# A change to a kernel

A Trainium2 kernel in raw Bass. Each change is traced through the code before it is run; then its result is given, and at the end why.

## The inputs

From the reference program:

~~~python
kernel_name = 'mk_adj_preln_d1_adj_r2_9f0a53'
_drawn_inputs = setup_inputs
def setup_inputs(seed: int=0):
    np.random.seed(seed)
    _w = jnp.asarray
    def _rec_inputs():
        import jax
        import jax.numpy as jnp
        _gk = jax.random.key(seed)
        x = -0.0002928 + 1 * jax.random.normal(jax.random.fold_in(_gk, 1), (64, 128, 128), jnp.float32)
        _w = (1.0 + jnp.arange(128, dtype=jnp.float32)) ** (-0.5)
        _w = _w / _w.mean()
        _pij = jnp.clip(0.03125 * _w[:, None] * _w[None, :], 0.0, 1.0)
        _a = jax.random.uniform(jax.random.fold_in(_gk, 2), (64, 128, 128)) < _pij
        adj = _a.astype(jnp.int32)
        return (x, adj)
    x, adj = _rec_inputs()
    def _L0_gnn_setup():
        import jax, jax.numpy as jnp
        import numpy as np
        OUT = 128
        NUM_LAYERS = 3
        def _gru_cell(inp, h, w_ih, w_hh, b_ih, b_hh):
            gi = inp @ w_ih.T + b_ih
            gh = h @ w_hh.T + b_hh
            i_r, i_z, i_n = jnp.split(gi, 3, axis=-1)
            h_r, h_z, h_n = jnp.split(gh, 3, axis=-1)
            r = jax.nn.sigmoid(i_r + h_r)
            z = jax.nn.sigmoid(i_z + h_z)
            n = jnp.tanh(i_n + r * h_n)
            return (1.0 - z) * n + z * h
        key = jax.random.key(seed)
        ks = jax.random.split(key, 8)
        B, N, D = (32, 256, 128)
        x = jax.random.normal(ks[0], (B, N, D), dtype=jnp.float32)
        adj = jax.random.randint(ks[1], (B, N, N), 0, 2, dtype=jnp.int32)
        s = 1.0 / np.sqrt(OUT)
        weight = jax.random.uniform(ks[2], (NUM_LAYERS, OUT, OUT), jnp.float32, -s, s)
        w_ih = jax.random.uniform(ks[3], (3 * OUT, OUT), jnp.float32, -s, s)
        w_hh = jax.random.uniform(ks[4], (3 * OUT, OUT), jnp.float32, -s, s)
        b_ih = jax.random.uniform(ks[5], (3 * OUT,), jnp.float32, -s, s)
        b_hh = jax.random.uniform(ks[6], (3 * OUT,), jnp.float32, -s, s)
        return {'x': x, 'adj': adj, 'weight': weight, 'w_ih': w_ih, 'w_hh': w_hh, 'b_ih': b_ih, 'b_hh': b_hh}
    _L0_gnn_all = _L0_gnn_setup()
    _L0_gnn_in = {k: v for k, v in _L0_gnn_all.items() if k in ('weight', 'w_ih', 'w_hh', 'b_ih', 'b_hh')}
    del _L0_gnn_all
    return {'x': x, 'adj': adj, 'L0_gnn_weight': _L0_gnn_in['weight'], 'L0_gnn_w_ih': _L0_gnn_in['w_ih'], 'L0_gnn_w_hh': _L0_gnn_in['w_hh'], 'L0_gnn_b_ih': _L0_gnn_in['b_ih'], 'L0_gnn_b_hh': _L0_gnn_in['b_hh']}
def setup_inputs(seed=0):
    import zlib
    import numpy as np
    out = dict(_drawn_inputs(seed))
    spreads = {}
    factors = {}
    for name, (base, spread) in spreads.items():
        noise = np.random.default_rng([zlib.crc32(name.encode()), seed]).standard_normal(out[name].shape)
        drawn = base * np.exp(spread * noise) if base else spread * noise
        out[name] = jnp.asarray(drawn.astype(out[name].dtype))
    for name, factor in factors.items():
        out[name] = (out[name] * factor).astype(out[name].dtype)
    return out
~~~

## The kernel

This version passes the check below. Lines that stand in the diff are not repeated here, as marked.

~~~python
from contextlib import ExitStack
import concourse.bass as bass
from concourse import mybir
F32 = mybir.dt.float32
F16 = mybir.dt.float16
I32 = mybir.dt.int32
ALU = mybir.AluOpType
ACT = mybir.ActivationFunctionType
AX_X = mybir.AxisListType.X
P = 128
GPG = 4
N = GPG * P
LAYERS = 3
R, Z, NN = range(3)
GATES = 3
WHH = LAYERS
SLOTS_W = LAYERS + 1
EPS = 1e-5
H_SCALE = 2.0 ** 11
# ... lines 20 to 78 stand in the diff
        def psum(name):
            return ctx.enter_context(nc.psum_tensor(name, [P, N], F32))
        def sem(name):
            return ctx.enter_context(nc.semaphore(name))
        ps_r, ps_z, ps_hn = psum("ps_r"), psum("ps_z"), psum("ps_hn")
        ps_in = [psum("ps_in0"), psum("ps_in1")]
        ps_u, ps_turn, ps_turn0 = psum("ps_u"), psum("ps_turn"), psum("ps_turn0")
        def halves(bank):
            return bank[:, :].bitcast(F16).rearrange("p (c n) -> p c n", c=2)
        x_all = sb("x_all", [P, graphs * P], F32)
        adj_int = sb("adj_int", [P, graphs * P], I32)
        adj_one = sb("adj_one", [P, graphs * P], F16)
        ident = sb("ident", [P, P], F32)
        ident16 = sb("ident16", [P, P], F16)
        ident_out = sb("ident_out", [P, P], F16)
        wih_rows = sb("wih_rows", [P, GATES, P], F32)
        wl_rows = sb("wl_rows", [P, LAYERS, P], F32)
        wih_t = sb("wih_t", [P, GATES, P], F32)
        wl_t = sb("wl_t", [P, LAYERS, P], F32)
        w_rows = sb("w_rows", [P, GATES, SLOTS_W, P], F32)
        w_hi = sb("w_hi", [P, GATES, SLOTS_W, P], F16)
        w_lo = sb("w_lo", [P, GATES, SLOTS_W, P], F16)
        bias_rows = sb("bias_rows", [2 * GATES, P], F32)
        biases = sb("biases", [P, 2 * GATES], F32)
        bias_ih, bias_hh = biases[:, 0:GATES], biases[:, GATES:2 * GATES]
        w_top = sb("w_top", [P, GATES], F32)
        w_scale = sb("w_scale", [P, GATES], F32)
        back_scale = sb("back_scale", [P, GATES], F32)
        gate_bias = sb("gate_bias", [P, GATES], F32)
# ... lines 108 to 121 stand in the diff
        rn_sb = sb("rn_sb", [P, N], F32)
# ... lines 123 to 128 stand in the diff
        s_rows, s_const, s_wturn, s_whi, s_wlo = (
            sem("s_rows"), sem("s_const"), sem("s_wturn"), sem("s_whi"), sem("s_wlo"))
        s_bn, s_mom, s_var, s_inv, s_normed, s_one = (
            sem("s_bn"), sem("s_mom"), sem("s_var"), sem("s_inv"), sem("s_normed"), sem("s_one"))
        s_hi0, s_nodes0, s_turn0, s_state16_0, s_state0 = (
            sem("s_hi0"), sem("s_nodes0"), sem("s_turn0"), sem("s_state16_0"), sem("s_state0"))
        s_agg, s_uhi, s_ulo = sem("s_agg"), sem("s_uhi"), sem("s_ulo")
        s_pr, s_pn, s_pz = sem("s_pr"), sem("s_pn"), sem("s_pz")
        s_r, s_z, s_rn, s_nsum, s_tanh = sem("s_r"), sem("s_z"), sem("s_rn"), sem("s_nsum"), sem("s_tanh")
        s_diff, s_step, s_state, s_hi, s_lo = (
            sem("s_diff"), sem("s_step"), sem("s_state"), sem("s_hi"), sem("s_lo"))
        s_turn = sem("s_turn")
        s_taken = [None] + [sem(f"s_taken{l}") for l in range(1, LAYERS + 1)]
        block = ctx.enter_context(nc.Block())
        def wait_before(eng, s, value):
# ... lines 144 to 156 stand in the diff
        def _(sp):
# ... lines 158 to 186 stand in the diff
                wh, wl = w_hi[:, gate, slot, :], w_lo[:, gate, slot, :]
                pe.matmul(bank[:, :], wh, hi, start=first, stop=False)
# ... lines 189 to 206 stand in the diff
                        m = pe.transpose(bank[:, s * P:(s + 1) * P], w_rows[:, g, s, :], ident[:, :])
                    m.then_inc(s_wturn, 1)
# ... lines 209 to 233 stand in the diff
                product(ps_z, Z, WHH, hi, lo, True, False)
            def input_part(it):
                hi, lo, s = u16[:, 0, :], u16[:, 1, :], it.layer - 1
# ... lines 237 to 287 stand in the diff
                    act.wait_ge(s_prod, g + 1)
                    act.activation(w_rows[:, g, 0:LAYERS, :].rearrange("p l d -> p (l d)"), bank[:, 0:LAYERS * P],
                                   ACT.Copy, scale=1.0 / U_SCALE).then_inc(s_rows, 1)
                for g, bank in enumerate((ps_r, ps_z, ps_u)):
                    act.wait_ge(s_wturn, g + 1)
                    act.activation(w_hi[:, g, :, :].rearrange("p s e -> p (s e)"), bank[:, :],
                                   ACT.Copy).then_inc(s_whi, 1)
                act.wait_ge(s_const, 3)
# ... lines 296 to 302 stand in the diff
                wait_before(act, s_rn, it.n)
                act.activation(r_sb[:, :], ps_r[:, :], ACT.Sigmoid,
# ... lines 305 to 311 stand in the diff
                act.wait_ge(s_agg, it.n + 1)
# ... lines 313 to 360 stand in the diff
                dve.memset(half_neg[:, :], -0.5).then_inc(s_ident16, 1)
# ... lines 362 to 371 stand in the diff
                                      AX_X, ALU.max, apply_absolute_value=True).then_inc(s_scale, 1)
                dve.wait_ge(s_scale, GATES)
                dve.tensor_scalar(w_top[:, :], w_top[:, :], 2.0 ** -60, 2.0 ** 60, ALU.max, ALU.min).then_inc(s_scale, 1)
                dve.wait_ge(s_scale, GATES + 1)
                top_bits = w_top[:, :].bitcast(I32)
                dve.tensor_scalar(top_bits, top_bits, EXPONENT_BITS, None, ALU.bitwise_and).then_inc(s_scale, 1)
                dve.wait_ge(s_scale, GATES + 2)
                dve.reciprocal(w_scale[:, :], w_top[:, :]).then_inc(s_scale, 1)
                dve.tensor_scalar(back_scale[:, :], w_top[:, :], 1.0 / (W_TOP * H_SCALE), None, ALU.mult).then_inc(s_scale, 1)
                dve.wait_ge(s_scale, GATES + 4)
# ... lines 382 to 391 stand in the diff
                dve.tensor_scalar(bhn_scaled[:, :], bias_hh[:, NN:NN + 1], w_scale[:, NN:NN + 1], W_TOP * H_SCALE,
                                  ALU.mult, ALU.mult).then_inc(s_const, 1)
# ... lines 394 to 424 stand in the diff
                dve.scalar_tensor_tensor(out=u16[:, 1, :], in0=ps_u[:, :], scalar=U_SCALE, in1=u16[:, 0, :],
                                         op0=ALU.mult, op1=ALU.subtract).then_inc(s_ulo, 1)
            def n_sum(it):
                dve.wait_ge(s_r, it.n + 1)
                dve.scalar_tensor_tensor(out=rn_sb[:, :], in0=ps_hn[:, :], scalar=bhn_scaled[:, :], in1=r_sb[:, :],
# ... lines 430 to 493 stand in the diff
                pool.memset(ident[:, :], 0.0).then_inc(s_zero, 1)
# ... lines 495 to 533 stand in the diff
    from concourse.bass_utils import run_bass_kernel_spmd
    nc = bacc.Bacc("TRN2", target_bir_lowering=False, num_devices=1)
    names = ["x", "adj", "L0_gnn_weight", "L0_gnn_w_ih", "L0_gnn_w_hh", "L0_gnn_b_ih", "L0_gnn_b_hh"]
    arrays, args = {}, []
    for name in names:
        a = np.ascontiguousarray(inputs[name])
        arrays[f"in_{name}"] = a
        args.append(nc.dram_tensor(f"in_{name}", a.shape, mybir.dt.from_np(a.dtype), kind="ExternalInput").ap())
    shape = inputs["x"].shape
    args.append(nc.dram_tensor("out_h", shape, F32, kind="ExternalOutput").ap())
    build(nc, *args)
    done = run_bass_kernel_spmd(nc, [arrays], core_ids=[0])
    return done.results[0]["out_h"]
~~~

## The check

Each version is built for the chip and then run in the instruction-level simulator with its race detector on. The run must end, and the outputs must be finite and agree with the reference within bounds. A version can fail by a data race, a semaphore race, a deadlock, NaN or inf, wrong values, a read of memory that it has not written, or a refusal by the build. The simulator fills memory that was never written with NaN and refuses most reads of bytes that still belong to an earlier tile.

## Change 1, to the kernel above

~~~diff
--- before.py
+++ after.py
@@ -20,59 +20,32 @@
 U_SCALE = 2.0 ** -6
 W_TOP = 2.0 ** 13
 EXPONENT_BITS = 0x7F800000
-POS = 2 * LAYERS
+BATCH = 4
+ITEMS = LAYERS * BATCH
+LAG = 3
+STATS_AT = {3: 0, 5: 1, 8: 2, 11: 3}
+NORM_AT = {4: 0, 6: 1, 9: 2, 12: 3}
+SPLIT_AT = {5: 0, 7: 1, 10: 2, 13: 3}
+TURN0_AT = {6: 0, 8: 1, 11: 2, 14: 3}
 class Item:
-    def __init__(self, n, k, layer, ab):
-        self.n, self.layer, self.ab = n, layer, ab
-        self.pair = k - layer
-        self.group = 2 * self.pair + ab
+    def __init__(self, q, m):
+        self.n = q * ITEMS + m
+        self.layer = m % ITEMS // BATCH + 1
+        self.j = m % BATCH
+        self.group = (q + m // ITEMS) * BATCH + self.j
+        self.parity = m % 2
 class Step:
-    def __init__(self, pos, item, back, early, early_before):
-        self.pos, self.item, self.back = pos, item, back
-        self.early, self.early_before = early, early_before
-def slot_items(t, pairs):
-    return [(l, ab) for l in (3, 2, 1) for ab in (0, 1) if 0 <= t - l < pairs]
-def slot_steps(t, k, pairs):
-    first = sum(len(slot_items(s, pairs)) for s in range(t))
-    base = first if isinstance(k, int) else k * POS - (t * POS - first)
-    order = [(s, l, ab) for s in range(max(t - 3, 0), t + 1) for l, ab in slot_items(s, pairs)]
-    here = len(order) - len(slot_items(t, pairs))
-    n_of = {item: i - here for i, item in enumerate(order)}
-    def item(i):
-        if not 0 <= i < len(order):
-            return None
-        s, l, ab = order[i]
-        return Item(base + (i - here), k + (s - t), l, ab)
-    def early(i):
-        if not 0 <= i < len(order):
-            return False
-        s, l, ab = order[i]
-        return l > 1 and n_of.get((s - 1, l - 1, ab), -99) == i - here - 2
-    steps = []
-    for pos in range(POS):
-        l, ab = 3 - pos // 2, pos % 2
-        i = order.index((t, l, ab)) if (t, l, ab) in order else None
-        if i is None:
-            steps.append(Step(pos, None, [None] * 4, False, False))
-        else:
-            steps.append(Step(pos, item(i), [item(i - j) for j in range(4)], early(i), early(i - 1)))
-    return steps
-def drain_steps(t, pairs):
-    order = [(t, l, ab) for l, ab in slot_items(t, pairs)]
-    total = sum(len(slot_items(s, pairs)) for s in range(t + 1))
-    last = [Item(total - len(order) + i, t, l, ab) for i, (_, l, ab) in enumerate(order)]
-    for j in range(1, 4):
-        back = [None] * 4
-        for b in range(j, 4):
-            if 0 <= len(last) - 1 + j - b < len(last):
-                back[b] = last[len(last) - 1 + j - b]
-        yield Step(None, None, back, True, True)
+    def __init__(self, q, m, first=0, last=None):
+        def item(i):
+            return Item(q, i) if i >= first and (last is None or i <= last) else None
+        self.m = m
+        self.item = item(m)
+        self.back = [item(m - i) for i in range(LAG + 1)]
+        self.turned_before = item(m - LAG - 1)
 def build(nc, x, adj, weight, w_ih, w_hh, b_ih, b_hh, out):
     graphs = x.shape[0]
     groups = graphs // GPG
-    pairs = groups // 2
-    steady = range(LAYERS, pairs)
-    last_slot = pairs + LAYERS - 1
+    batches = groups // BATCH
     with ExitStack() as ctx:
         def sb(name, shape, dt):
             return ctx.enter_context(nc.sbuf_tensor(name, shape, dt))
@@ -108,14 +81,14 @@
         neg_scale = sb("neg_scale", [P, 1], F32)
         bhn_scaled = sb("bhn_scaled", [P, 1], F32)
         half_neg = sb("half_neg", [P, GPG], F32)
-        stats = sb("stats", [P, 2, GPG, 6], F32)
-        moments = sb("moments", [P, 2, GPG, 2], F32)
-        var_eps = sb("var_eps", [P, 2, GPG], F32)
-        inv_std = sb("inv_std", [P, 2, GPG], F32)
-        normed = sb("normed", [P, 2, N], F32)
-        state = sb("state", [P, LAYERS + 1, 2, N], F32)
-        state16 = sb("state16", [P, LAYERS + 1, 2, 2, N], F16)
-        nodes16 = sb("nodes16", [P, LAYERS, 2, 2, N], F16)
+        stats = sb("stats", [P, BATCH, GPG, 6], F32)
+        moments = sb("moments", [P, BATCH, GPG, 2], F32)
+        var_eps = sb("var_eps", [P, BATCH, GPG], F32)
+        inv_std = sb("inv_std", [P, BATCH, GPG], F32)
+        normed = sb("normed", [P, BATCH, N], F32)
+        state = sb("state", [P, 2, BATCH, N], F32)
+        state16 = sb("state16", [P, 2, BATCH, 2, N], F16)
+        nodes16 = sb("nodes16", [P, 2, BATCH, 2, N], F16)
         u16 = sb("u16", [P, 2, N], F16)
         r_sb = sb("r_sb", [P, N], F32)
         z_sb = sb("z_sb", [P, 2, N], F32)
@@ -123,6 +96,8 @@
         diff = sb("diff", [P, 2, N], F32)
         step_sb = sb("step_sb", [P, N], F32)
         s_w, s_x, s_adj, s_store = sem("s_w"), sem("s_x"), sem("s_adj"), sem("s_store")
+        s_x_first = [sem(f"s_x_first{j}") for j in range(BATCH)]
+        s_adj_first = [sem(f"s_adj_first{j}") for j in range(BATCH)]
         s_zero, s_ident, s_ident16, s_scale, s_bias = (
             sem("s_zero"), sem("s_ident"), sem("s_ident16"), sem("s_scale"), sem("s_bias"))
         s_wt, s_wt_sb, s_prod = sem("s_wt"), sem("s_wt_sb"), sem("s_prod")
@@ -144,13 +119,14 @@
             if isinstance(value, int) and value <= 0:
                 return
             eng.wait_ge(s, value)
-        def slots(eng, slot):
-            for t in range(steady.start):
-                slot(t, t)
-            with eng.Fori(steady.start, steady.stop) as k:
-                slot(steady.start, k)
-            for t in range(steady.stop, last_slot + 1):
-                slot(t, t)
+        def run(eng, step):
+            for m in range(LAG):
+                step(Step(0, m), 0, False)
+            with eng.Fori(0, batches - 1) as q:
+                for m in range(LAG, ITEMS + LAG):
+                    step(Step(q, m), q, True)
+            for m in range(LAG, ITEMS + LAG):
+                step(Step(batches - 1, m, last=ITEMS - 1), batches - 1, False)
         def group_columns(group):
             return bass.ds(group * N, N)
         @block.sync
@@ -158,29 +134,35 @@
             x_src = x.rearrange("g n d -> n g d")
             adj_src = adj.rearrange("g s t -> s g t")
             out_dst = out.rearrange("g n d -> n g d")
-            pair_graphs = 2 * GPG
-            def load(k):
-                first = k * pair_graphs if isinstance(k, int) else sp.snap(k * pair_graphs)
-                cols = bass.ds(first * P, 2 * N)
-                src = bass.ds(first, pair_graphs)
-                wait_before(sp, s_x, k * 16)
-                wait_before(sp, s_adj, k * 16)
-                sp.dma_start(x_all[:, cols].rearrange("p (g d) -> p g d", d=P), x_src[:, src, :]).then_inc(s_x, 16)
-                if isinstance(k, int):
+            for j in range(BATCH):
+                cols, src = slice(j * N, (j + 1) * N), slice(j * GPG, (j + 1) * GPG)
+                sp.dma_start(x_all[:, cols].rearrange("p (g d) -> p g d", d=P), x_src[:, src, :]).then_inc(s_x_first[j], 16)
+                if j == 0:
                     sp.dma_start(wih_rows[:, :, :], w_ih.rearrange("(g e) f -> e g f", e=P)).then_inc(s_w, 16)
                     sp.dma_start(wl_rows[:, :, :], weight.rearrange("l d f -> d l f")).then_inc(s_w, 16)
-                    sp.dma_start(w_rows[:, :, WHH, :], w_hh.rearrange("(g e) f -> e g f", e=P)).then_inc(s_w, 16)
                     sp.dma_start(bias_rows[0:GATES, :], b_ih.rearrange("(g e) -> g e", e=P)).then_inc(s_w, 16)
                     sp.dma_start(bias_rows[GATES:2 * GATES, :], b_hh.rearrange("(g e) -> g e", e=P)).then_inc(s_w, 16)
+                    sp.dma_start(w_rows[:, :, WHH, :], w_hh.rearrange("(g e) f -> e g f", e=P)).then_inc(s_w, 16)
+                sp.dma_start(adj_int[:, cols].rearrange("p (g d) -> p g d", d=P), adj_src[:, src, :]).then_inc(s_adj_first[j], 16)
+            first_pair = BATCH // 2
+            def load(pair):
+                first = pair * (2 * GPG) if isinstance(pair, int) else sp.snap(pair * (2 * GPG))
+                cols, src = bass.ds(first * P, 2 * N), bass.ds(first, 2 * GPG)
+                if not isinstance(pair, int):
+                    sp.wait_ge(s_x, (pair - first_pair) * 16)
+                    sp.wait_ge(s_adj, (pair - first_pair) * 16)
+                sp.dma_start(x_all[:, cols].rearrange("p (g d) -> p g d", d=P), x_src[:, src, :]).then_inc(s_x, 16)
                 sp.dma_start(adj_int[:, cols].rearrange("p (g d) -> p g d", d=P), adj_src[:, src, :]).then_inc(s_adj, 16)
-            load(0)
-            with sp.Fori(1, pairs) as k:
-                load(k)
+            load(first_pair)
+            with sp.Fori(first_pair + 1, groups // 2) as pair:
+                load(pair)
             with sp.Fori(0, groups) as g:
                 sp.wait_ge(s_taken[LAYERS], g + 1)
                 sp.dma_start(out_dst[:, bass.ds(g * GPG, GPG), :],
                              x_all[:, group_columns(g)].rearrange("p (g d) -> p g d", d=P)).then_inc(s_store, 16)
             sp.wait_ge(s_store, groups * 16)
+        def source(it):
+            return 0 if it.layer == 1 else 1
         @block.tensor
         def _(pe):
             def product(bank, gate, slot, hi, lo, first, last):
@@ -189,18 +171,20 @@
                 pe.matmul(bank[:, :], wh, lo, start=False, stop=False)
                 return pe.matmul(bank[:, :], wl, hi, start=False, stop=last)
             def setup():
+                pe.wait_ge(s_ident, 1)
                 pe.wait_ge(s_w, 5 * 16)
-                pe.wait_ge(s_ident, 1)
+                for l in range(LAYERS):
+                    pe.transpose(ps_z[:, l * P:(l + 1) * P], wl_rows[:, l, :], ident[:, :])
+                m = pe.transpose(ps_u[:, 0:2 * GATES], bias_rows[:, :], ident[0:2 * GATES, 0:2 * GATES])
+                m.then_inc(s_wt, 1)
                 for g in range(GATES):
-                    pe.transpose(ps_r[:, g * P:(g + 1) * P], wih_rows[:, g, :], ident[:, :])
-                for l in range(LAYERS):
-                    m = pe.transpose(ps_z[:, l * P:(l + 1) * P], wl_rows[:, l, :], ident[:, :])
-                m = pe.transpose(ps_u[:, 0:2 * GATES], bias_rows[:, :], ident[0:2 * GATES, 0:2 * GATES])
+                    m = pe.transpose(ps_r[:, g * P:(g + 1) * P], wih_rows[:, g, :], ident[:, :])
                 m.then_inc(s_wt, 1)
                 pe.wait_ge(s_wt_sb, 2)
                 for g, bank in enumerate((ps_hn, ps_in[0], ps_in[1])):
                     pe.matmul(bank[:, 0:LAYERS * P], wih_t[:, g, :], wl_t[:, :, :].rearrange("p l d -> p (l d)"),
                               start=True, stop=True).then_inc(s_prod, 1)
+                pe.wait_ge(s_bias, 1)
                 for g, bank in enumerate((ps_r, ps_z, ps_u)):
                     pe.wait_ge(s_rows, GATES + 1 + g)
                     for s in range(SLOTS_W):
@@ -209,25 +193,26 @@
                 pe.wait_ge(s_wlo, GATES)
                 pe.wait_ge(s_ident16, 3)
             def aggregate(it):
-                l, ab = it.layer, it.ab
-                if l == 1:
+                if it.layer == 1:
                     pe.wait_ge(s_nodes0, it.group + 1)
                     pe.wait_ge(s_one, it.group + 1)
                 else:
-                    pe.wait_ge(s_taken[l - 1], it.group + 1)
+                    pe.wait_ge(s_taken[it.layer - 1], it.group + 1)
                 wait_before(pe, s_ulo, it.n)
                 for b in range(GPG):
                     cols = slice(b * P, (b + 1) * P)
                     a = adj_one[:, bass.ds(it.group * N + b * P, P)]
-                    pe.matmul(ps_u[:, cols], nodes16[:, l - 1, ab, 0, cols], a, start=True, stop=False)
-                    m = pe.matmul(ps_u[:, cols], nodes16[:, l - 1, ab, 1, cols], a, start=False, stop=True)
+                    pe.matmul(ps_u[:, cols], nodes16[:, source(it), it.j, 0, cols], a, start=True, stop=False)
+                    m = pe.matmul(ps_u[:, cols], nodes16[:, source(it), it.j, 1, cols], a, start=False, stop=True)
                 m.then_inc(s_agg, 1)
-            def hidden_part(it):
-                hi, lo = (state16[:, it.layer - 1, it.ab, c, :] for c in (0, 1))
+            def hidden_part_r(it):
+                hi, lo = (state16[:, source(it), it.j, c, :] for c in (0, 1))
                 if it.layer == 1:
                     pe.wait_ge(s_state16_0, it.group + 1)
                 wait_before(pe, s_r, it.n)
                 product(ps_r, R, WHH, hi, lo, True, False)
+            def hidden_part(it):
+                hi, lo = (state16[:, source(it), it.j, c, :] for c in (0, 1))
                 wait_before(pe, s_rn, it.n)
                 product(ps_hn, NN, WHH, hi, lo, True, True)
                 wait_before(pe, s_z, it.n)
@@ -237,51 +222,56 @@
                 pe.wait_ge(s_ulo, it.n + 1)
                 product(ps_r, R, s, hi, lo, False, True).then_inc(s_pr, 1)
                 wait_before(pe, s_diff, it.n - 1)
-                product(ps_in[parity(it)], NN, s, hi, lo, True, True).then_inc(s_pn, 1)
+                product(ps_in[it.parity], NN, s, hi, lo, True, True).then_inc(s_pn, 1)
                 product(ps_z, Z, s, hi, lo, False, True).then_inc(s_pz, 1)
-            def turn(it, before):
-                l, ab = it.layer, it.ab
+            def turn(it, st):
                 pe.wait_ge(s_lo, it.n + 1)
+                before = st.turned_before
                 if before is not None:
                     pe.wait_ge(s_taken[before.layer], before.group + 1)
+                else:
+                    pe.wait_ge(s_rn, st.item.n)
                 for b in range(GPG):
                     cols = slice(b * P, (b + 1) * P)
                     for c in (0, 1):
-                        part = state16[:, l, ab, c, cols]
-                        if l < LAYERS:
+                        part = state16[:, 1, it.j, c, cols]
+                        if it.layer < LAYERS:
                             m = pe.transpose(halves(ps_turn)[:, c, cols], part, ident16[:, :])
                         else:
                             m = pe.matmul(ps_turn[:, cols], part, ident_out[:, :], start=(c == 0), stop=(c == 1))
                 m.then_inc(s_turn, 1)
-            def turn_normed(group, ab):
+            def turn_normed(group, j):
                 pe.wait_ge(s_nodes0, group + 1)
                 wait_before(pe, s_state16_0, group)
                 for b in range(GPG):
                     cols = slice(b * P, (b + 1) * P)
                     for c in (0, 1):
-                        m = pe.transpose(halves(ps_turn0)[:, c, cols], nodes16[:, 0, ab, c, cols], ident16[:, :])
+                        m = pe.transpose(halves(ps_turn0)[:, c, cols], nodes16[:, 0, j, c, cols], ident16[:, :])
                 m.then_inc(s_turn0, 1)
-            def slot(t, k):
-                for st in slot_steps(t, k, pairs):
-                    if st.item is not None:
-                        if st.early and st.back[2] is not None:
-                            turn(st.back[2], st.back[3])
-                        aggregate(st.item)
-                        hidden_part(st.item)
-                        input_part(st.item)
-                        if not st.early and st.back[2] is not None:
-                            turn(st.back[2], st.back[3])
-                    if st.pos in (1, 2) and 0 <= t - 1 < pairs:
-                        turn_normed(2 * (k - 1) + st.pos - 1, st.pos - 1)
+            def step(st, q, prepare):
+                it, b3 = st.item, st.back[3]
+                if it is not None:
+                    aggregate(it)
+                    hidden_part_r(it)
+                if b3 is not None:
+                    turn(b3, st)
+                if it is not None:
+                    hidden_part(it)
+                if prepare and st.m in TURN0_AT:
+                    turn_normed((q + 1) * BATCH + TURN0_AT[st.m], TURN0_AT[st.m])
+                elif isinstance(q, int) and q == 0 and st.m < LAG:
+                    turn_normed(st.m + 1, st.m + 1)
+                if it is not None:
+                    input_part(it)
             setup()
-            slots(pe, slot)
-            for st in drain_steps(last_slot, pairs):
-                if st.back[2] is not None:
-                    turn(st.back[2], st.back[3])
+            turn_normed(0, 0)
+            run(pe, step)
         @block.scalar
         def _(act):
             def setup():
-                act.wait_ge(s_wt, 1)
+                act.wait_ge(s_ident16, 1)
+                act.activation(r_sb[:, 0:1], half_neg[:, 0:1], ACT.Sigmoid)
+                act.wait_ge(s_wt, 2)
                 act.activation(wih_t[:, :, :].rearrange("p g e -> p (g e)"), ps_r[:, 0:GATES * P],
                                ACT.Copy).then_inc(s_wt_sb, 1)
                 for g, bank in enumerate((ps_hn, ps_in[0], ps_in[1])):
@@ -296,7 +286,7 @@
             def gate_z(it):
                 act.wait_ge(s_pz, it.n + 1)
                 wait_before(act, s_step, it.n - 1)
-                act.activation(z_sb[:, parity(it), :], ps_z[:, :], ACT.Sigmoid,
+                act.activation(z_sb[:, it.parity, :], ps_z[:, :], ACT.Sigmoid,
                                bias=gate_bias[:, Z:Z + 1], scale=neg_scale[:, :]).then_inc(s_z, 1)
             def gate_r(it):
                 act.wait_ge(s_pr, it.n + 1)
@@ -305,7 +295,7 @@
                                bias=gate_bias[:, R:R + 1], scale=back_scale[:, R:R + 1]).then_inc(s_r, 1)
             def gate_n(it):
                 act.wait_ge(s_nsum, it.n + 1)
-                bank = ps_in[parity(it)]
+                bank = ps_in[it.parity]
                 act.activation(bank[:, :], bank[:, :], ACT.Tanh,
                                bias=biases[:, NN:NN + 1], scale=back_scale[:, NN:NN + 1]).then_inc(s_tanh, 1)
             def u_hi(it):
@@ -313,48 +303,45 @@
                 act.activation(u16[:, 0, :], ps_u[:, :], ACT.Copy, scale=U_SCALE).then_inc(s_uhi, 1)
             def state_hi(it):
                 act.wait_ge(s_state, it.n + 1)
-                act.activation(state16[:, it.layer, it.ab, 0, :], state[:, it.layer, it.ab, :],
-                               ACT.Copy).then_inc(s_hi, 1)
+                act.activation(state16[:, 1, it.j, 0, :], state[:, 1, it.j, :], ACT.Copy).then_inc(s_hi, 1)
             def take_turned(it):
                 act.wait_ge(s_turn, it.n + 1)
-                act.activation(nodes16[:, it.layer, it.ab, :, :].rearrange("p c n -> p (c n)"),
+                act.activation(nodes16[:, 1, it.j, :, :].rearrange("p c n -> p (c n)"),
                                ps_turn[:, :].bitcast(F16), ACT.Copy).then_inc(s_taken[it.layer], 1)
-            def take_normed(group, ab):
+            def take_normed(group, j):
                 act.wait_ge(s_turn0, group + 1)
-                act.activation(state16[:, 0, ab, :, :].rearrange("p c n -> p (c n)"),
+                act.activation(state16[:, 0, j, :, :].rearrange("p c n -> p (c n)"),
                                ps_turn0[:, :].bitcast(F16), ACT.Copy).then_inc(s_state16_0, 1)
-            def slot(t, k):
-                for st in slot_steps(t, k, pairs):
-                    if st.item is not None:
-                        _, b1, b2, b3 = st.back
-                        if b1 is not None:
-                            gate_z(b1)
-                        if st.early:
-                            if b3 is not None and not st.early_before and b3.layer < LAYERS:
-                                take_turned(b3)
-                            state_hi(b2)
-                            if b2.layer < LAYERS:
-                                take_turned(b2)
-                        u_hi(st.item)
-                        if b1 is not None:
-                            gate_n(b1)
-                        if not st.early:
-                            if b2 is not None:
-                                state_hi(b2)
-                            if b3 is not None and not st.early_before and b3.layer < LAYERS:
-                                take_turned(b3)
-                        gate_r(st.item)
-                    if st.pos in (2, 3) and 0 <= t - 1 < pairs:
-                        take_normed(2 * (k - 1) + st.pos - 2, st.pos - 2)
-            setup()
-            slots(act, slot)
-            for st in drain_steps(last_slot, pairs):
-                _, b1, b2, b3 = st.back
+            def normed_hi(group, j):
+                act.wait_ge(s_normed, (group + 1) * GPG)
+                act.activation(nodes16[:, 0, j, 0, :], normed[:, j, :], ACT.Relu).then_inc(s_hi0, 1)
+            def step(st, q, prepare):
+                it, b1, b2, b3 = st.back
                 if b1 is not None:
                     gate_z(b1)
+                if it is not None:
+                    u_hi(it)
+                if b1 is not None:
                     gate_n(b1)
                 if b2 is not None:
                     state_hi(b2)
+                if b3 is not None and b3.layer < LAYERS:
+                    take_turned(b3)
+                if prepare and st.m in SPLIT_AT:
+                    normed_hi((q + 1) * BATCH + SPLIT_AT[st.m], SPLIT_AT[st.m])
+                if it is not None:
+                    gate_r(it)
+                if prepare and st.m in TURN0_AT:
+                    take_normed((q + 1) * BATCH + TURN0_AT[st.m], TURN0_AT[st.m])
+                elif isinstance(q, int) and q == 0 and st.m < LAG:
+                    take_normed(st.m + 1, st.m + 1)
+                    if st.m + 2 < BATCH:
+                        normed_hi(st.m + 2, st.m + 2)
+            setup()
+            normed_hi(0, 0)
+            take_normed(0, 0)
+            normed_hi(1, 1)
+            run(act, step)
         @block.vector
         def _(dve):
             def setup():
@@ -362,10 +349,11 @@
                 dve.wait_ge(s_ident, 1)
                 dve.tensor_copy(ident16[:, :], ident[:, :]).then_inc(s_ident16, 1)
                 dve.tensor_scalar(ident_out[:, :], ident[:, :], 1.0 / H_SCALE, None, ALU.mult).then_inc(s_ident16, 1)
-            def setup_weights():
+            def turn_weights():
                 dve.wait_ge(s_wt, 1)
                 dve.tensor_copy(wl_t[:, :, :].rearrange("p l d -> p (l d)"), ps_z[:, 0:LAYERS * P]).then_inc(s_wt_sb, 1)
                 dve.tensor_copy(biases[:, :], ps_u[:, 0:2 * GATES]).then_inc(s_bias, 1)
+            def scale_weights():
                 for g in range(GATES):
                     dve.wait_ge(s_rows, g + 1)
                     dve.tensor_reduce(w_top[:, g:g + 1], w_rows[:, g, :, :].rearrange("p s d -> p (s d)"),
@@ -382,10 +370,6 @@
                 for g in range(GATES):
                     rows = w_rows[:, g, :, :].rearrange("p s d -> p (s d)")
                     dve.tensor_scalar(rows, rows, w_scale[:, g:g + 1], W_TOP, ALU.mult, ALU.mult).then_inc(s_rows, 1)
-                for g, bank in enumerate((ps_r, ps_z, ps_u)):
-                    dve.wait_ge(s_whi, g + 1)
-                    dve.tensor_tensor(w_lo[:, g, :, :].rearrange("p s e -> p (s e)"), bank[:, :],
-                                      w_hi[:, g, :, :].rearrange("p s e -> p (s e)"), ALU.subtract).then_inc(s_wlo, 1)
                 dve.wait_ge(s_bias, 1)
                 dve.tensor_tensor(gate_bias[:, :], bias_ih, bias_hh, ALU.add).then_inc(s_bias, 1)
                 dve.tensor_scalar(neg_scale[:, :], back_scale[:, Z:Z + 1], -1.0, None, ALU.mult).then_inc(s_const, 1)
@@ -394,31 +378,34 @@
                 dve.wait_ge(s_bias, 2)
                 dve.tensor_scalar(gate_bias[:, Z:Z + 1], gate_bias[:, Z:Z + 1], -1.0, None, ALU.mult).then_inc(s_const, 1)
                 dve.wait_ge(s_const, 3)
+            def split_weights():
+                for g, bank in enumerate((ps_r, ps_z, ps_u)):
+                    dve.wait_ge(s_whi, g + 1)
+                    dve.tensor_tensor(w_lo[:, g, :, :].rearrange("p s e -> p (s e)"), bank[:, :],
+                                      w_hi[:, g, :, :].rearrange("p s e -> p (s e)"), ALU.subtract).then_inc(s_wlo, 1)
             def adjacency(group):
                 dve.tensor_scalar(adj_one[:, group_columns(group)], adj_int[:, group_columns(group)], 0.0, None,
                                   ALU.not_equal).then_inc(s_one, 1)
-            def norm_stats(group, ab):
+            def norm_stats(group, j):
                 for b in range(GPG):
-                    dve.bn_stats(stats[:, ab, b, :], x_all[:, bass.ds(group * N + b * P, P)]).then_inc(s_bn, 1)
+                    dve.bn_stats(stats[:, j, b, :], x_all[:, bass.ds(group * N + b * P, P)]).then_inc(s_bn, 1)
                 dve.wait_ge(s_bn, (group + 1) * GPG)
                 adjacency(group)
                 for b in range(GPG):
-                    dve.bn_aggr(moments[:, ab, b, :], stats[:, ab, b, :]).then_inc(s_mom, 1)
+                    dve.bn_aggr(moments[:, j, b, :], stats[:, j, b, :]).then_inc(s_mom, 1)
                 dve.wait_ge(s_mom, (group + 1) * GPG)
-                dve.tensor_scalar(var_eps[:, ab, :], moments[:, ab, :, 1], EPS, H_SCALE ** -2,
+                dve.tensor_scalar(var_eps[:, j, :], moments[:, j, :, 1], EPS, H_SCALE ** -2,
                                   ALU.add, ALU.mult).then_inc(s_var, 1)
-            def normalise(group, ab):
+            def normalise(group, j):
                 dve.wait_ge(s_inv, group + 1)
                 for b in range(GPG):
-                    dve.tensor_scalar(normed[:, ab, b * P:(b + 1) * P], x_all[:, bass.ds(group * N + b * P, P)],
-                                      moments[:, ab, b, 0:1], inv_std[:, ab, b:b + 1],
+                    dve.tensor_scalar(normed[:, j, b * P:(b + 1) * P], x_all[:, bass.ds(group * N + b * P, P)],
+                                      moments[:, j, b, 0:1], inv_std[:, j, b:b + 1],
                                       ALU.subtract, ALU.mult).then_inc(s_normed, 1)
-            def split_normed(group, ab):
-                dve.wait_ge(s_normed, (group + 1) * GPG)
-                dve.tensor_scalar(nodes16[:, 0, ab, 0, :], normed[:, ab, :], 0.0, None, ALU.max).then_inc(s_hi0, 1)
+            def normed_lo(group, j):
                 dve.wait_ge(s_hi0, group + 1)
-                dve.scalar_tensor_tensor(out=nodes16[:, 0, ab, 1, :], in0=normed[:, ab, :], scalar=0.0,
-                                         in1=nodes16[:, 0, ab, 0, :], op0=ALU.max,
+                dve.scalar_tensor_tensor(out=nodes16[:, 0, j, 1, :], in0=normed[:, j, :], scalar=0.0,
+                                         in1=nodes16[:, 0, j, 0, :], op0=ALU.max,
                                          op1=ALU.subtract).then_inc(s_nodes0, 1)
             def u_lo(it):
                 dve.wait_ge(s_uhi, it.n + 1)
@@ -430,64 +417,65 @@
                                          op0=ALU.add, op1=ALU.mult).then_inc(s_rn, 1)
                 dve.wait_ge(s_rn, it.n + 1)
                 dve.wait_ge(s_pn, it.n + 1)
-                bank = ps_in[parity(it)]
+                bank = ps_in[it.parity]
                 dve.tensor_tensor(bank[:, :], bank[:, :], rn_sb[:, :], ALU.add).then_inc(s_nsum, 1)
             def difference(it):
                 if it.layer == 1:
                     dve.wait_ge(s_state0, it.group + 1)
                 wait_before(dve, s_step, it.n - 1)
                 dve.wait_ge(s_tanh, it.n + 1)
-                dve.scalar_tensor_tensor(out=diff[:, parity(it), :], in0=ps_in[parity(it)][:, :], scalar=H_SCALE,
-                                         in1=state[:, it.layer - 1, it.ab, :], op0=ALU.mult,
+                dve.scalar_tensor_tensor(out=diff[:, it.parity, :], in0=ps_in[it.parity][:, :], scalar=H_SCALE,
+                                         in1=state[:, source(it), it.j, :], op0=ALU.mult,
                                          op1=ALU.subtract).then_inc(s_diff, 1)
             def state_lo(it):
                 dve.wait_ge(s_hi, it.n + 1)
-                dve.tensor_tensor(state16[:, it.layer, it.ab, 1, :], state[:, it.layer, it.ab, :],
-                                  state16[:, it.layer, it.ab, 0, :], ALU.subtract).then_inc(s_lo, 1)
+                dve.tensor_tensor(state16[:, 1, it.j, 1, :], state[:, 1, it.j, :],
+                                  state16[:, 1, it.j, 0, :], ALU.subtract).then_inc(s_lo, 1)
             def result(it):
                 dve.wait_ge(s_turn, it.n + 1)
                 cols = group_columns(it.group)
                 dve.tensor_tensor(x_all[:, cols], ps_turn[:, :], x_all[:, cols], ALU.add).then_inc(s_taken[LAYERS], 1)
-            def slot(t, k):
-                for st in slot_steps(t, k, pairs):
-                    if st.item is not None:
-                        _, b1, b2, b3 = st.back
-                        if b1 is not None:
-                            n_sum(b1)
-                        if st.early:
-                            if b3 is not None and not st.early_before and b3.layer == LAYERS:
-                                result(b3)
-                            state_lo(b2)
-                            if b2.layer == LAYERS:
-                                result(b2)
-                        u_lo(st.item)
-                        if not st.early and b2 is not None:
-                            state_lo(b2)
-                        if b1 is not None:
-                            difference(b1)
-                        if not st.early and b3 is not None and not st.early_before and b3.layer == LAYERS:
-                            result(b3)
-                    if st.pos in (0, 1) and 0 <= t - 1 < pairs:
-                        split_normed(2 * (k - 1) + st.pos, st.pos)
-                    if t < pairs and st.pos in (2, 3):
-                        if st.pos == 2:
-                            dve.wait_ge(s_x, (k + 1) * 16)
-                            dve.wait_ge(s_adj, (k + 1) * 16)
-                        norm_stats(2 * k + st.pos - 2, st.pos - 2)
-                    if t < pairs and st.pos in (4, 5):
-                        normalise(2 * k + st.pos - 4, st.pos - 4)
-                if t == 0:
-                    setup_weights()
-            setup()
-            slots(dve, slot)
-            for st in drain_steps(last_slot, pairs):
-                _, b1, b2, b3 = st.back
+            def prepare_first(j):
+                dve.wait_ge(s_x_first[j], 16)
+                dve.wait_ge(s_adj_first[j], 16)
+                norm_stats(j, j)
+            def step(st, q, prepare):
+                it, b1, b2, b3 = st.back
                 if b1 is not None:
                     n_sum(b1)
-                    difference(b1)
+                if it is not None:
+                    u_lo(it)
                 if b2 is not None:
                     state_lo(b2)
-                    result(b2)
+                if b1 is not None:
+                    difference(b1)
+                if b3 is not None and b3.layer == LAYERS:
+                    result(b3)
+                if prepare:
+                    if st.m in SPLIT_AT:
+                        normed_lo((q + 1) * BATCH + SPLIT_AT[st.m], SPLIT_AT[st.m])
+                    if st.m in STATS_AT:
+                        loads = (q + 1) * (BATCH // 2)
+                        dve.wait_ge(s_x, loads * 16)
+                        dve.wait_ge(s_adj, loads * 16)
+                        norm_stats((q + 1) * BATCH + STATS_AT[st.m], STATS_AT[st.m])
+                    if st.m in NORM_AT:
+                        normalise((q + 1) * BATCH + NORM_AT[st.m], NORM_AT[st.m])
+                elif isinstance(q, int) and q == 0 and st.m + 2 < BATCH:
+                    prepare_first(st.m + 2)
+                    normalise(st.m + 2, st.m + 2)
+                    normed_lo(st.m + 2, st.m + 2)
+            setup()
+            prepare_first(0)
+            turn_weights()
+            normalise(0, 0)
+            prepare_first(1)
+            scale_weights()
+            normalise(1, 1)
+            split_weights()
+            normed_lo(0, 0)
+            normed_lo(1, 1)
+            run(dve, step)
         @block.gpsimd
         def _(pool):
             def setup():
@@ -495,39 +483,40 @@
                 pool.wait_ge(s_zero, 1)
                 pool.affine_select(out=ident[:, :], in_=ident[:, :], compare_op=ALU.not_equal, fill=1.0, base=0,
                                    pattern=[[-1, P]], channel_multiplier=1).then_inc(s_ident, 1)
-            def inverse_std(group, ab):
+                pool.wait_ge(s_ident16, 1)
+            def inverse_std(group, j):
                 pool.wait_ge(s_var, group + 1)
-                pool.tensor_tensor(inv_std[:, ab, :], var_eps[:, ab, :], half_neg[:, :], ALU.pow).then_inc(s_inv, 1)
+                pool.tensor_tensor(inv_std[:, j, :], var_eps[:, j, :], half_neg[:, :], ALU.pow).then_inc(s_inv, 1)
             def new_state(it):
-                l, ab = it.layer, it.ab
                 pool.wait_ge(s_diff, it.n + 1)
                 pool.wait_ge(s_z, it.n + 1)
                 wait_before(pool, s_state, it.n)
-                pool.tensor_tensor(step_sb[:, :], diff[:, parity(it), :], z_sb[:, parity(it), :],
+                pool.tensor_tensor(step_sb[:, :], diff[:, it.parity, :], z_sb[:, it.parity, :],
                                    ALU.mult).then_inc(s_step, 1)
                 pool.wait_ge(s_step, it.n + 1)
-                pool.tensor_tensor(state[:, l, ab, :], state[:, l - 1, ab, :], step_sb[:, :],
+                pool.tensor_tensor(state[:, 1, it.j, :], state[:, source(it), it.j, :], step_sb[:, :],
                                    ALU.add).then_inc(s_state, 1)
-            def state_normed(group, ab):
+            def state_normed(group, j):
                 pool.wait_ge(s_state16_0, group + 1)
-                pool.tensor_tensor(state[:, 0, ab, :], state16[:, 0, ab, 0, :], state16[:, 0, ab, 1, :],
+                pool.tensor_tensor(state[:, 0, j, :], state16[:, 0, j, 0, :], state16[:, 0, j, 1, :],
                                    ALU.add).then_inc(s_state0, 1)
-            def slot(t, k):
-                for st in slot_steps(t, k, pairs):
-                    if st.item is not None and st.back[1] is not None:
-                        new_state(st.back[1])
-                    if st.pos in (2, 3) and 0 <= t - 1 < pairs:
-                        state_normed(2 * (k - 1) + st.pos - 2, st.pos - 2)
-                    if st.pos in (3, 4) and t < pairs:
-                        inverse_std(2 * k + st.pos - 3, st.pos - 3)
-            setup()
-            pool.wait_ge(s_ident16, 1)
-            slots(pool, slot)
-            for st in drain_steps(last_slot, pairs):
+            def step(st, q, prepare):
                 if st.back[1] is not None:
                     new_state(st.back[1])
-def parity(it):
-    return it.ab
+                if prepare:
+                    if st.m in STATS_AT:
+                        inverse_std((q + 1) * BATCH + STATS_AT[st.m], STATS_AT[st.m])
+                    if st.m in TURN0_AT:
+                        state_normed((q + 1) * BATCH + TURN0_AT[st.m], TURN0_AT[st.m])
+                elif isinstance(q, int) and q == 0 and st.m < LAG:
+                    if st.m + 2 < BATCH:
+                        inverse_std(st.m + 2, st.m + 2)
+                    state_normed(st.m + 1, st.m + 1)
+            setup()
+            inverse_std(0, 0)
+            inverse_std(1, 1)
+            state_normed(0, 0)
+            run(pool, step)
 def kernel(**inputs):
     import numpy as np
     from concourse import bacc
~~~

### Trace

1. Hunks, in order.
- Constants: BATCH=4, ITEMS=12, LAG=3, tables STATS_AT, NORM_AT, SPLIT_AT, TURN0_AT; `Item`, `Step` rewritten; groups=16, batches=4.
- Buffers: stats, moments, var_eps, inv_std, normed get 4 slots; state, state16, nodes16 become [2, BATCH] with slot 1 updated in place over layers.
- Semaphores s_x_first[4], s_adj_first[4]; `run` replaces `slots`.
- sync: four single-group loads, then pairs 2..7.
- tensor: setup order, `hidden_part_r` split off, turn with `turned_before`, step.
- scalar: a warm-up Sigmoid, normed_hi moved here with Relu.
- vector: weight setup split in three; prepare_first.
- gpsimd: same steps.

2. Item numbering. For q, m: n=12q+m, layer=m%12//4+1, group=4(q+m//12)+j. At m=12, n=12(q+1), layer 1, group 4(q+1). The loop covers m=3..14 for q=0..2, so n=3..38; the tail q=3, m=3..14, last=11 gives items 39..47 and drains. Total 48 = 16*3. The prologue calls `Step(0, m)` with first=0, so negatives are None. In the loop m=3, `turned_before=item(-1)` is None since first=0, for every q. That is the special branch `pe.wait_ge(s_rn, st.item.n)`.

3. Does that branch order ps_turn? At m=3, turn(b3) with b3 = item n=12q, writing ps_turn. The prior user is item 12q-1, layer 3, read by `result` on vector. At vector step m=14 of q-1: b3 = n 12q-1 (m=11), result issued in that step. The m=3 tensor step waits s_rn >= 12q+3, incremented by n_sum of item 12q+2, which vector issues in its step m=3 first, after step 14's result. Is completion implied? n_sum(b1) first instruction is after result in issue order; same-engine issue order is not completion. Between them, at step m=14: result(11), normed_lo (TURN0 has 14, SPLIT_AT has 13), none at 14; then step m=3 of q: `dve.wait_ge(s_r, ...)`, then the s_rn instruction. The Vector page says the engine is strict FIFO with a DRAIN after each op so that the next op does not start until the pipe empties; the hazard it describes is a write not yet visible, while result's PSUM read precedes. So result's read of ps_turn is finished in effect before n_sum finishes. The tensor engine waits for the completion of n_sum, which came after result; in-order completion on one engine covers it. For q=0, s_rn >= 3 is harmless: item 2's n_sum on vector at step m=3. Does it need anything from the PE's step 3 later than this wait? n_sum(2) needs s_r>=3, s_pn>=3, from PE step 2; fine. In fact s_rn is incremented before the s_pn wait. Loop-register value st.item.n = q*12+3 is an expression, as elsewhere.

4. Other `turned_before`: for m=4, item(0), waits s_taken[layer 1] >= group+1. s_taken[l] counts per group in order: correct. Tail: m=12,13,14 it is None with turned_before m-4=8,9,10, layer 3, present. Tail m=3 has item 3, so st.item is not None.

5. Nodes16 slot 1 reuse. take_turned(item l, j) writes nodes16[1,j] after aggregate of item (l,j) has read it (for l=2). Item m's take at step m+3 after s_turn, itself after PE's aggregate(m) in PE order, with PE completions ordered. Closed. Next aggregate, item m+4, waits s_taken[l-1] >= group+1; step m+4 comes after step m+3. state16 slot 1: state_hi(item m, layer 2) at step m+2 overwrites hi of layer 1's state, read by hidden_part(m) on PE at step m. state_hi waits s_state of m, which follows s_z(m), s_pz(m), after PE products of m. Turn of item m-4 read the same slot at PE step m-1, earlier. state_lo waits s_hi. hidden_part(m+4) reads state16 slot 1 written by m: aggregate waits s_taken[l-1], chained from s_turn, from s_lo. For a layer-3 turn of the old group then layer 1 of the new: layer 1 state_hi at step m+2 passes through s_pz of the later item, after the turn in PE order. Closed.

6. State slot 1, in place: new_state(m) writes state[1,j] from state[1,j]; state_hi and state_lo of item m-4 read it. state_lo(m-4) occurs at vector step m-2; Pool waits s_diff(m), issued at vector step m+1, after. state_hi(m-4) finished before state_lo via s_hi. difference(m) reads state[1,j]: the chain of s_state(m-4) through s_hi, s_lo, s_turn. Pool's own RAW on state from item m-4: same partitions, and the s_state wait `it.n` covers earlier items.

7. Layer 1 slot 0 reuse across batches. state16[0,j] is written by take_normed of next batch at TURN0_AT m=6,8,11,14 for j=0..3, read by hidden_part(m=0..3) of this batch. take_normed waits s_turn0 from PE's turn_normed, after those products. state_normed of next batch writes state[0,j] at Pool steps 6,8,11,14 for j=0..3, previously read by difference(j) on vector at step j+1 and by new_state(j) on Pool. Pool order: new_state(5) waits s_diff >= 6, covering difference(0). At step 14, j=3 used at item 3. Closed. nodes16[0,j] hi is written by normed_hi at SPLIT_AT m=5,7,10,13, read by aggregate(j) and by the old turn_normed. ACT at step 5 after take_turned(2), s_turn>=3, PE step 5's turn; past aggregate(0). Also old normed_lo for j read it; s_nodes0 precedes. normed_lo writes slot after s_hi0. Closed.

8. normed, moments: normalise(m=4) waits s_inv(group+1); inverse_std on Pool at step 3, norm_stats on vector at step 3. normed[j] overwritten, prior reader normed_hi/lo long before: lo through the chain s_nodes0, s_agg, s_uhi back to vector, hi through s_hi0. norm_stats overwrites moments[j]: prior read by normalise, whose s_normed chain is observed via s_hi0. var_eps read by Pool: s_inv. bn counts: s_bn>=(group+1)*4, and normal order groups 0..15. Group order: 0,1,2,3 in prologue (m=0,1 handles 2,3), then 4 at q=0 m=3. Good. inverse_std order on Pool: 0,1,2,3, then 4.

9. Prologue circularity. Vector: prepare_first(0); turn_weights waits s_wt 1; normalise(0) waits s_inv; scale_weights waits s_rows 1..3 from ACT, which needs s_wt 2, s_prod; PE waits s_wt_sb 2. Pool inverse_std(0),(1), then state_normed(0) waits s_state16_0. ACT setup finishes w_hi after PE s_wturn, then s_const 3 (from scale_weights), then normed_hi(0), take_normed(0) needing s_turn0; PE's `setup` waits s_wlo 3 (split_weights), then turn_normed(0,0) needs s_nodes0 1: normed_lo(0) needs s_hi0 1, ACT's normed_hi(0). ACT then take_normed(0), normed_hi(1); vector normed_lo(1). PE step 0: aggregate(0), r, hidden, turn_normed(1), input_part(0) waits s_ulo. ACT step 0: u_hi(0), gate_r(0), take_normed(1), normed_hi(2). Vector step 0: u_lo(0), prepare_first(2), normalise(2) waiting s_inv 3: Pool's inverse_std(2) sits in step 0, after state_normed(0), fed by take_normed(0). Then normed_lo(2) waits s_hi0 3: ACT after gate_r(0), s_pr(0) needs u_lo(0), done. PE step 1 gate: turn_normed(2) needs s_nodes0 3. Step 2: turn_normed(3) needs normed_lo(3), vector step 1, needs ACT normed_hi(3) in step 1 after gate_r(1) and take_normed(2), the latter's PE turn_normed(2) before input_part(1). gate_r(1) needs s_ulo(1), vector step 1 before. Pool inverse_std(3) in step 1 follows new_state(0), needing s_diff(0) and s_z(0): vector step 1 difference(0) precedes prepare. No cycle.

10. Steady cycle at TURN0: PE step 6 turn_normed waits normed_lo at vector step 5; then ACT take_normed at 6 after gate_r(6), needing PE input_part(6) later, no wait back on s_turn0. PE `turn_normed` waits `s_state16_0 >= group`, taken at an earlier step. Step 14 and the next m=3: aggregate(12..15) needs s_nodes0 of the new groups; m=15 (next loop's m=3, group j=3) has its s_state16_0 taken at step 14, and the Pool's state_normed at 14. For m=12 (group j=0) at 6. Fine. ACT at PE step 3: hidden_part_r waits s_state16_0 group+1, take_normed at ACT step 14 needs nothing from PE step 3.

11. PE turn(b3) at step m before input_part(m): waits s_lo(m-3); vector state_lo(b2=m-3) at step m-1, after u_lo(m-1), fine. At step m, aggregate for m waits s_taken(m-4): ACT step m-1. Its order there: gate_z(m-2), u_hi(m-1), gate_n, state_hi, take_turned(m-4) with PE turn at step m-1. Vector m-1: n_sum(m-2), u_lo(m-1), state_lo(m-3) all need ACT parts that precede. Closed. Adjacent turn at m=3 waits s_rn>=12q+3, n_sum(2) at vector step 3, needs gate_r(2) in ACT step 2. Closed.

12. Loads. s_x: pairs 2..7; load(2) counts 16; the loop waits (pair-2)*16 before each, so one in flight. Vector at q: loads=(q+1)*2, wait 32(q+1): q=0 needs pairs 2,3, groups 4..7; q=2 needs 96 = six pairs. Semaphore race? One outstanding, so exact. s_w: five DMAs, wait 80. s_store shared but only final 16*16 waited.

13. Setup weights: s_wt 1 now at ps_z/ps_u; ACT waits 2 for ps_r. Then w_rows turn writes ps_r, ps_z, ps_u: `pe.wait_ge(s_bias, 1)` covers ps_u's biases copy and vector's earlier ps_z; ps_r read by ACT is covered by s_wt_sb 2. s_wt_sb 2 = ACT + vector wl_t. `half_neg` read by ACT after `s_ident16 >= 1`: half_neg memset is printed as the first increment, `dve.memset(half_neg[:, :], -0.5).then_inc(s_ident16, 1)`, ahead of the two tensor ops. The warm-up writes r_sb[:,0:1] unsignalled; gate_r(0) overwrites on ACT in order with many semaphore waits between. Would a detector need a semaphore for same-engine WAW? The later waits on PE depend on ACT's subsequent completions, so the order is covered.

14. Relu on ACT of normed to fp16 equals max(0) rounding; legal. SBUF: x_all 32 KiB, adj_int 32, adj_one 16, normed 8, state 16, state16 16, nodes16 16, weights about 18: near 170 KiB of about 208. Previously state 16, state16 16, nodes16 12, normed 4: growth about 8.

15. PSUM banks: r, z, hn, in0, in1, u, turn, turn0 = 8. ps_in by parity: 12 is even, so parity n%2 holds. `wait_before(s_diff, n-1)` covers it. ps_turn0: PE writes after s_state16_0 >= group. result: out store waits s_taken[3] >= g+1; x_all group g was read by normalise earlier, whose s_normed chain is observed via s_hi0.

16. Forecast: no fault found. The riskiest access is the ps_turn rewrite at m=3, where the previous result is ordered only through s_rn of a later Vector instruction; `pe.wait_ge(s_rn, st.item.n)` closes it given in-order Vector completion. The version is expected to pass.

Verdict before the run: it passes the check (chance of passing: 77 in 100).

### Result

The version passed the check.

## Why change 1 passed

A near version failed with a data race:

~~~text
RaceCondition: Single-core race (core 0)
WRITE(ident) without proper synchronization with prior op READ(ident) which is Activation instruction #1, but this WRITE is only synchronized with Activation instructions through #0.
Prior Instruction I-1506 : ACT Activation wait:S[s_zero]>=1 out=[dt.float32@r_sb_set:[[512, 128], [1, 1]]] in=[dt.float32@ident_set:[[128, 128], [1, 1]], 0, 1, 0] func=ActivationFunctionType.Sigmoid 
[cut]
~~~

From that version to this one:

~~~diff
--- before.py
+++ after.py
@@ -270,6 +270,6 @@
         def _(act):
             def setup():
-                act.wait_ge(s_zero, 1)
-                act.activation(r_sb[:, 0:1], ident[:, 0:1], ACT.Sigmoid)
+                act.wait_ge(s_ident16, 1)
+                act.activation(r_sb[:, 0:1], half_neg[:, 0:1], ACT.Sigmoid)
                 act.wait_ge(s_wt, 2)
                 act.activation(wih_t[:, :, :].rearrange("p g e -> p (g e)"), ps_r[:, 0:GATES * P],
~~~

The easiest place to break is the new ACT warm-up at the head of `setup`, which runs early and raises no semaphore. It now reads `half_neg[:, 0:1]` behind `act.wait_ge(s_ident16, 1)`. That value is first reached by `dve.memset(half_neg[:, :], -0.5).then_inc(s_ident16, 1)`, and the printed lines write `half_neg` nowhere else: the operand is ready, and no later writer can collide with the read.

The near version read `ident[:, 0:1]` behind `act.wait_ge(s_zero, 1)`. The same value also releases Pool's in-place `pool.affine_select(out=ident[:, :], in_=ident[:, :], ...)`. The memset reaches both, but nothing makes Pool wait for ACT, so the write may meet the read. The message names ACT instruction #1, I-1506, waiting on `s_zero`, as the reader; its print is cut before the writer, but the only printed write of `ident` after the memset is the `affine_select`.

The deciding rule, from the message, is that a write must be synchronized with the earlier read of the same bytes; the statement of the Trainium skill (Trainium Architecture — The Big Picture) that unsynced concurrent access to the same memory is a real hazard agrees. The steady schedule also holds: `pe.wait_ge(s_rn, st.item.n)` guards `ps_turn` at m=3.

On a chip. No chip run of this version is shown, and a pass in the simulator leaves that open.

The trace in hindsight. Step 13 decided the place the near version broke: it traced `half_neg` to its printed memset and its wait. It did not ask whether anyone later overwrites the operand, which was the near fault; no printed line does. Step 16 ranked the `ps_turn` rewrite as riskiest, and step 3 had closed it through Vector order. Step 3 credits the Vector page with a strict FIFO that the PSUM and TensorE pages state. The item numbers, wait values and sizes recount: items 3 to 38 then 39 to 47, 32 to 96 on `s_x`, 8 KiB of growth. Step 13's doubt about same-engine overwrite of `r_sb` is met by the waits here: ACT waits on `s_prod` before `gate_r(0)`, and PE raises that only after `s_wt_sb` 2, which counts ACT's `wih_t` activation behind the warm-up.

To carry over. When a change adds an early dummy read on one engine, check not only that its operand is already written but that no other engine rewrites those bytes behind the same semaphore value.
